# A change to a kernel

A Trainium2 kernel in raw Bass. Each change is traced through the code before it is run; then its result is given, and at the end why.

## The inputs

From the reference program:

~~~python
kernel_name = 'mk_flamingo_gated_d1_seqx_r8_b9fb14'
~~~

The reference program's inputs, by name, type and shape:

~~~text
x: float32 [128, 64, 128]
ctx_1024: float32 [128, 64, 128]
fside_Bx1xSxS2_0: float32 [128, 1, 64, 64]
g_xattn: float32 [1]
g_ffn: float32 [1]
L0_xattn_Wq: float32 [1024, 128]
L0_xattn_Wk: float32 [1024, 128]
L0_xattn_Wv: float32 [1024, 128]
L0_xattn_Wo: float32 [128, 1024]
L0_ffn_Wg: float32 [128, 8]
L0_ffn_bg: float32 [8]
L0_ffn_W1: float32 [8, 128, 256]
L0_ffn_b1: float32 [8, 256]
L0_ffn_W2: float32 [8, 256, 128]
L0_ffn_b2: float32 [8, 128]
~~~

## The kernel

This version passes the check below. Parts that the changes do not touch are left out, as marked.

~~~python
from contextlib import ExitStack
import concourse.bass as bass
from concourse import mybir
F32 = mybir.dt.float32
F16 = mybir.dt.float16
I32 = mybir.dt.int32
ALU = mybir.AluOpType
ACT = mybir.ActivationFunctionType
AX = mybir.AxisListType
B, S, D = 128, 64, 128
H, DV = 16, 64
E, HID = 8, 256
EPS = 1e-5
P = 128
N = 512
NBANK = 8
NSCORE = 2
TILES = B // 2
GT = N // P
GB = N // S
GROUPS = B // GB
JG = H // 2
C = H * DV // P
CL = 4
HC = HID // P
WS = 32.0
NX, NX2, NPB = 4, 2, 3
U = 2 * P
CHUNKS = (4, 4, 4, 3, 1)
ENDS = [sum(CHUNKS[:k + 1]) for k in range(len(CHUNKS))]
CHUNK_OF = [k for k, m in enumerate(CHUNKS) for _ in range(m)]
CAP = [N * m for m in CHUNKS]
MAX_I = max(CAP) // U
MAX_TILES = 4 * max(CHUNKS) + 7
SLOTS_IN = (0, 1, 2, 0, 3)
ROWS = [E * max(CAP[k] for k in range(len(CHUNKS)) if SLOTS_IN[k] == i) + 8 * U for i in range(4)]
ZERO_STEP = 1024
ZEROED = [(i, n) for i in range(4) for n in range(ROWS[i] * D // P // ZERO_STEP)]
UNITS = [k for k, m in enumerate(CHUNKS) for _ in range(4 * m + 7)]
FIRST_UNIT = [UNITS.index(k) for k in range(len(CHUNKS))]
LAST_UNIT = [FIRST_UNIT[k] + UNITS.count(k) - 1 for k in range(len(CHUNKS))]
NW, NR, NG = 6, 3, 4
B1_AT, B2_AT, WPACK = HID + HC * D, HID + HC * D + HC, HID + HC * D + HC + D
W1H_AT, W1L_AT, W2H_AT, W2L_AT = 0, HID, 2 * HID, 2 * HID + HC * D
def unit_steps():
    ready = [GB * (e + 2) + 1 for e in ENDS]
    steps = []
    for n, k in enumerate(UNITS):
        window = ready[k + 1] - ready[k] if k + 1 < len(ready) and ENDS[k] + 2 < GROUPS else 1
        at = ready[k] + (n - FIRST_UNIT[k]) * window // UNITS.count(k)
        steps.append(max(at, steps[-1] + 1) if steps else at)
    return steps
def combine_steps():
    steps = []
    for idx in range(GROUPS * GT):
        at = UNIT_STEP[LAST_UNIT[CHUNK_OF[idx // GT]]] + 5
        steps.append(max(at, steps[-1] + 1) if steps else at)
    return steps
UNIT_STEP = unit_steps()
COMBINE_STEP = combine_steps()
FIRST, LAST = -GB, COMBINE_STEP[-1] + 4
def within(i, n):
    return 0 <= i < n
def unit_at(s):
    return UNIT_STEP.index(s) if s in UNIT_STEP else None
def combine_at(s):
    return COMBINE_STEP.index(s) if s in COMBINE_STEP else None
def three_passes(e, dst, lhs, rhs, start=True, stop=True):
    e.matmul(dst, lhs[0], rhs[0], start=start, stop=False, skip_group_check=True)
    e.matmul(dst, lhs[0], rhs[1], start=False, stop=False, skip_group_check=True)
    return e.matmul(dst, lhs[1], rhs[0], start=False, stop=stop, skip_group_check=True)
def flamingo_block(nc, x, ctx, mask, g_xattn, g_ffn, Wq, Wk, Wv, Wo, Wg, bg, W1, b1, W2, b2, out):
    stack = ExitStack()
    with stack:
        def sb(name, shape, dt=F32):
            return stack.enter_context(nc.sbuf_tensor(name, shape, dt))
        def sem(name):
            return stack.enter_context(nc.semaphore(name))
        ident = sb("ident", [P, P])
        ones16 = sb("ones16", [P, P], F16)
        before16 = sb("before16", [P, P], F16)
        tri = sb("tri", [P, E, E])
        expert_row = sb("expert_row", [P, E])
        pick_no = sb("pick_no", [P, 2])
        tile_no = sb("tile_no", [1, MAX_TILES])
        tile_row = sb("tile_row", [1, MAX_TILES])
        zeros = sb("zeros", [P, N // 2])
        aH, aL = (sb(f"a{p}", [P, H, D], F16) for p in "HL")
        wvH, wvL = (sb(f"wv{p}", [P, 2, C // CL, DV, CL], F16) for p in "HL")
        woH, woL = (sb(f"wo{p}", [P, C, D], F16) for p in "HL")
        wgH, wgL = (sb(f"wg{p}", [P, E], F16) for p in "HL")
        bgrow = sb("bgrow", [P, E])
        gates = sb("gates", [P, 2])
        tanh_gates = sb("tanh_gates", [P, 2])
        out_scale = sb("out_scale", [P, 1])
        x_raw = sb("x_raw", [P, NX, GT, D])
        ctx_raw = sb("ctx_raw", [P, 2, GT, D])
        mask_raw = sb("mask_raw", [P, 2, GB, S])
        stats = sb("stats", [P, 2, GT, 6])
        meanvar = sb("meanvar", [P, 2, GT, 2])
# ... lines 101 to 104 left out
        x2hat = sb("x2hat", [P, 2, GT, D])
        xtH, xtL = (sb(f"xt{p}", [P, 2, N], F16) for p in "HL")
        ctH, ctL = (sb(f"ct{p}", [P, 2, N], F16) for p in "HL")
        qH, qL = (sb(f"q{p}", [P, 2, JG, GB, 2, S], F16) for p in "HL")
        x2 = sb("x2", [P, NX2, GT, D])
        prob = sb("prob", [P, NPB, JG, S])
# ... lines 111 to 137 left out
        slot = sb("slot", [P, GROUPS, 2, GT], I32)
# ... lines 139 to 147 left out
        tile_list = sb("tile_list", [1, 3, 2, MAX_TILES], I32)
        def as_f32(tensor, pattern):
            return tensor.rearrange(pattern).bitcast(F32)
        rows_at = NW * WPACK
        rest = rows_at + NR * 2 * D
        arena = sb("arena", [P, rest + 2 * HC * U + 2 * 2 * D + NG * 2 * D])
# ... lines 154 to 171 left out
        bank = [stack.enter_context(nc.psum_tensor(f"bank{i}", [P, N], F32)) for i in range(NBANK)]
        w_dram = nc.dram_tensor("expert_weights", (E, P, WPACK), F32).ap()
        x2_dram = nc.dram_tensor("x2_rows", (B, S, D), F32).ap()
        slots = [nc.dram_tensor(f"slots{i}", (ROWS[i], D), F32).ap() for i in range(4)]
        s_load = {name: sem(f"loaded_{name}") for name in (
            "Wq", "Wk", "Wv", "Wo", "Wg", "W1", "W2", "bg", "g_xattn", "g_ffn")}
        s_x = [sem(f"loaded_x{i}") for i in range(NX)]
        s_ctx = [sem(f"loaded_ctx{i}") for i in range(2)]
        s_mask = sem("loaded_mask")
        s_place = [[sem(f"placed_v{buf}{g2}") for g2 in range(2)] for buf in range(2)]
        s_w_dram = sem("weights_in_dram")
        s_zeroed = [sem(f"slots_zeroed{i}") for i in range(4)]
        s_x2_out = [sem(f"x2_in_dram{i}") for i in range(2)]
        s_x2_back = [sem(f"x2_back{i}") for i in range(2)]
        s_rows_in = [sem(f"slot_rows_in{i}") for i in range(NR)]
        s_w_in = [sem(f"expert_in{i}") for i in range(NW)]
        s_y_stored = [sem(f"y_stored{i}") for i in range(2)]
        s_store = [sem(f"stored{i}") for i in range(2)]
        s_scatter = [sem(f"scattered{i}") for i in range(2)]
        s_gather = [sem(f"gathered{i}") for i in range(NG)]
        s_wpe, s_xT, s_ctxT, s_x2T = sem("weights_pe"), sem("xT"), sem("ctxT"), sem("x2T")
        s_q, s_v, s_scores, s_pt, s_pv, s_wo = (sem(n) for n in ("q", "v", "scores", "pt", "pv", "wo"))
        s_logit, s_pos, s_slotT, s_hid, s_y = (sem(n) for n in ("logit", "positions", "slotT", "hid", "y"))
        s_wact, s_xT_high, s_ctxT_high = (sem(n) for n in ("weights_high", "xT_high", "ctxT_high"))
        s_q_high, s_v_high, s_exp, s_pt_high, s_pt_out, s_o_high = (
            sem(n) for n in ("q_high", "v_high", "exp", "pt_high", "pt_out", "o_high"))
        s_tanh, s_gate_exp, s_x2T_high, s_slot_high, s_relu, s_hid_high = (
            sem(n) for n in ("tanh", "gate_exp", "x2T_high", "slot_high", "relu", "hid_high"))
        s_wdve, s_scale = sem("weights_low"), sem("out_scale")
        s_xT_low, s_ctxT_low, s_x2T_low = sem("xT_low"), sem("ctxT_low"), sem("x2T_low")
        s_q_low = [sem(f"q_low{i}") for i in range(2)]
        s_v_low, s_max, s_shift, s_sum, s_inv, s_o_low, s_res = (
            sem(n) for n in ("v_low", "max", "shift", "sum", "inverse", "o_low", "residual"))
        s_marked, s_mask_in = sem("score_banks_marked"), sem("mask_in_bank")
        s_ln = [{k: sem(f"ln{w}_{k}") for k in ("stats", "aggr", "var", "shift", "rows")} for w in range(2)]
        s_logit_in, s_gt, s_eq, s_gmax, s_gshift = (sem(n) for n in ("logit_in", "gt", "eq", "gate_max", "gate_shift"))
        s_rank, s_picked, s_onehot, s_weighed, s_pexp, s_psum, s_pinv, s_weight = (
            sem(n) for n in ("rank", "picked", "onehot", "weighed", "pick_exp", "pick_sum", "pick_inv", "pick_weight"))
        s_count_new, s_count, s_place_at, s_slot_of, s_slot_f, s_slot = (
            sem(n) for n in ("count_new", "count", "place_at", "slot_of", "slot_f", "slot"))
        s_over, s_tiles_of, s_tiles_tri, s_tiles_before, s_tiles_to, s_passed, s_expert, s_passed_tiles, s_base, s_start, s_list = (
            sem(n) for n in ("over", "tiles_of", "tiles_tri", "tiles_before", "tiles_to", "passed", "tile_expert", "passed_tiles",
# ... lines 214 to 220 left out
        def q_lowered(g, h):
            return s_q_low[h % 2], g * (H // 2) + h // 2 + 1
        def x_loaded(g):
            return s_x[g % NX], 16 * (g // NX + 1)
        def ctx_loaded(g):
            return s_ctx[g % 2], 16 * (g // 2 + 1)
        def placed(t, g2):
            return s_place[t % 2][g2], 64 * (t // 2 + 1)
        def x2_stored(g):
            return s_x2_out[g % 2], 16 * (g // 2 + 1)
        def scattered(g):
            return s_scatter[g % 2], 16 * 2 * GT * (g // 2 + 1)
        def unit_rows_in(n):
            return s_rows_in[n % NR], 16 * (n // NR + 1)
        def unit_weights_in(n):
            return s_w_in[n % NW], 16 * (n // NW + 1)
        def unit_stored(n):
            return s_y_stored[n % 2], 16 * (n // 2 + 1)
        score_bank, turn = bank[:NSCORE], bank[NSCORE:]
        taken, bank_of = [], {}
        def bk(*name):
            return bank_of[name]
# ... lines 243 to 258 left out
        def take_bank(*name):
            bank_of[name] = turn[len(taken) % len(turn)]
            taken.append(name)
            return evicted(taken[-1 - len(turn)]) if len(taken) > len(turn) else []
        block = stack.enter_context(nc.Block())
        @block.tensor
        def _(pe):
            def transposes(name, g, src, after, count):
                for freed in take_bank(name, g):
                    pe.wait_ge(*freed)
                pe.wait_ge(*after)
                for t in range(GT):
                    last = pe.transpose(bk(name, g)[:, t * P:(t + 1) * P], src[:, t, :], ident[:, :])
                last.then_inc(count, 1)
            def queries(g, h):
                for freed in take_bank("Q", g, h):
                    pe.wait_ge(*freed)
                if h == 0:
                    pe.wait_ge(s_xT_low, g + 1)
                if g == 0 and h % 4 == 0:
                    pe.wait_ge(s_wdve, h // 4 + 1)
                three_passes(pe, bk("Q", g, h)[:, :], (aH[:, h, :], aL[:, h, :]),
                             (xtH[:, g % 2, :], xtL[:, g % 2, :])).then_inc(s_q, 1)
            def values(t, g2):
                g, i = t // GT, t % GT
                for freed in take_bank("V", t, g2):
                    pe.wait_ge(*freed)
                if i == 0:
                    pe.wait_ge(s_ctxT_low, g + 1)
                if t == 0:
                    pe.wait_ge(s_wdve, H // 4 + 2)
                three_passes(pe, bk("V", t, g2)[:, :], [c[:, g % 2, i * P:(i + 1) * P] for c in (ctH, ctL)],
                             [w[:, g2, :, :, :].rearrange("p a d c -> p (a d c)") for w in (wvH, wvL)]).then_inc(s_v, 1)
            def scores(b):
                g, i = b // GB, b % GB
                cols = slice(i * S, (i + 1) * S)
                pe.wait_ge(s_mask_in, b + 1)
                if i == 0:
                    pe.wait_ge(*q_lowered(g, H - 2))
                    pe.wait_ge(*q_lowered(g, H - 1))
                    pe.wait_ge(s_ctxT_low, g + 1)
                dst = score_bank[b % NSCORE]
                for jg in range(JG):
                    lhs = [q[:, g % 2, jg, i, :, :].rearrange("p a q -> p (a q)") for q in (qH, qL)]
                    last = three_passes(pe, dst[:, jg * S:(jg + 1) * S], lhs,
                                        (ctH[:, g % 2, cols], ctL[:, g % 2, cols]), start=False)
                last.then_inc(s_scores, 1)
            def transpose_probs(b):
                for freed in take_bank("PT", b):
                    pe.wait_ge(*freed)
                pe.wait_ge(s_normal, b + 1)
                p = prob[:, b % NPB, :, :].rearrange("p j k -> p (j k)")
                for j in range(4):
                    last = pe.transpose(bk("PT", b)[:, j * P:(j + 1) * P], p[:, j * P:(j + 1) * P], ident[:, :])
                last.then_inc(s_pt, 1)
            def probs_values(b):
                t = b // 2
                for freed in take_bank("PV", b):
                    pe.wait_ge(*freed)
                pe.wait_ge(s_pt_low, b + 1)
                pe.wait_ge(*placed(t, 0))
                pe.wait_ge(*placed(t, 1))
                for c in range(C):
                    cols = slice(c * S, (c + 1) * S)
                    lhs = [v[:, t % 2, b % 2, c // CL, :, :, c % CL].rearrange("p g d -> p (g d)") for v in (vdH, vdL)]
                    last = three_passes(pe, bk("PV", b)[:, cols], lhs, (ptH[:, b % 2, cols], ptL[:, b % 2, cols]))
                last.then_inc(s_pv, 1)
            def project_out(t):
                for freed in take_bank("Wo", t):
                    pe.wait_ge(*freed)
                if t == 0:
                    pe.wait_ge(s_wdve, H // 4 + 4)
                pe.wait_ge(s_o_low, 2 * t + 2)
                for c in range(C):
                    lhs = [o[:, t % 2, c, :, :].rearrange("p b q -> p (b q)") for o in (otH, otL)]
                    last = three_passes(pe, bk("Wo", t)[:, 0:D], lhs, (woH[:, c, :], woL[:, c, :]),
                                        start=(c == 0), stop=(c == C - 1))
                last.then_inc(s_wo, 1)
            def route(g):
                for freed in take_bank("logit", g):
                    pe.wait_ge(*freed)
                if g == 0:
                    pe.wait_ge(s_wdve, H // 4 + 5)
                pe.wait_ge(s_x2T_low, g + 1)
                for t in range(GT):
                    last = three_passes(pe, bk("logit", g)[:, t * E:(t + 1) * E],
                                        [half[:, t * P:(t + 1) * P] for half in (x2tH, x2tL)], (wgH[:, :], wgL[:, :]))
                last.then_inc(s_logit, 1)
            def positions(g):
# ... lines 348 to 364 left out
                pe.matmul(dst[:, 0:GT * E], before16[:, :], chosen.rearrange("p t e -> p (t e)"),
                          start=False, stop=True, skip_group_check=True).then_inc(s_pos, 1)
            def turn_slots(n):
                for freed in take_bank("slotT", n):
                    pe.wait_ge(*freed)
                pe.wait_ge(*unit_rows_in(n))
                for t in range(2):
                    last = pe.transpose(bk("slotT", n)[:, t * P:(t + 1) * P], slot_rows[:, n % NR, t, :], ident[:, :])
                last.then_inc(s_slotT, 1)
            def hidden(n):
                for freed in take_bank("hid", n):
                    pe.wait_ge(*freed)
                pe.wait_ge(*unit_weights_in(n))
                pe.wait_ge(s_slot_low, n + 1)
                w1 = w_ring16[:, n % NW, :]
                for c in range(HC):
                    cols = c * P
                    last = three_passes(pe, bk("hid", n)[:, c * U:(c + 1) * U],
                                        [w1[:, w + cols:w + cols + P] for w in (W1H_AT, W1L_AT)],
                                        [x[:, n % 2, :] for x in (slot_xtH, slot_xtL)])
                last.then_inc(s_hid, 1)
# ... lines 386 to 422 left out
            for s in range(FIRST, LAST):
                g, i = s // GB, s % GB
                sooner = 2 if s < 0 else 0
                if within(g + 1, GROUPS):
                    queries(g + 1, 2 * i)
                if within(s // 2, TILES):
                    values(s // 2, s % 2)
                if within(g + 1, GROUPS):
                    queries(g + 1, 2 * i + 1)
                if i == 0 and within(g - 2, GROUPS):
                    route(g - 2)
                if unit_at(s) is not None:
                    turn_slots(unit_at(s))
                if within(s, B):
                    scores(s)
                if within(s - 2, B):
                    transpose_probs(s - 2)
                if unit_at(s - 1) is not None:
                    hidden(unit_at(s - 1))
                if i == 2 and within(g - 2, GROUPS):
                    positions(g - 2)
                if within(s - 3, B):
                    probs_values(s - 3)
                if s % 2 == 1 and within((s - 5) // 2, TILES):
                    project_out((s - 5) // 2)
                if unit_at(s - 2) is not None:
                    expert_out(unit_at(s - 2))
                if i == 6 and within(g + 2, GROUPS):
                    transposes("xT", g + 2, xhat, (s_ln[0]["rows"], g + 3), s_xT)
                if i == 6 - sooner and within(g + 1, GROUPS):
                    transposes("ctxT", g + 1, ctx_raw[:, (g + 1) % 2], ctx_loaded(g + 1), s_ctxT)
                if i == 7 and within(g - 1, GROUPS):
                    transposes("x2T", g - 1, x2hat[:, (g - 1) % 2], (s_ln[1]["rows"], g), s_x2T)
        @block.scalar
        def _(act):
            def queries_high(g, h):
                act.wait_ge(s_q, g * H + h + 1)
                if h == 0 and g >= 2:
                    act.wait_ge(s_scores, GB * (g - 1))
                if h == 0 and g == 0:
                    act.wait_ge(s_wdve, H // 4 + 5)
                j, h2, g2 = h // 4, h % 4 // 2, h % 2
                act.activation(qH[:, g % 2, 2 * j + g2, :, h2, :], bk("Q", g, h)[:, :].rearrange("p (b q) -> p b q", b=GB),
                               ACT.Copy).then_inc(s_q_high, 1)
            def transposed_high(name, g, high, after, freed, count):
                act.wait_ge(after, g + 1)
                if freed is not None:
                    act.wait_ge(*freed)
                act.activation(high, bk(name, g)[:, :], ACT.Copy).then_inc(count, 1)
            def ln_rows(w, g, src, dst, freed):
                act.wait_ge(s_ln[w]["shift"], g + 1)
                if freed is not None:
                    act.wait_ge(*freed)
                for t in range(GT):
                    last = act.activation(dst[:, t, :], src[:, t, :], ACT.Identity, bias=shift[:, w, t:t + 1],
                                          scale=rstd[:, w, t:t + 1])
                last.then_inc(s_ln[w]["rows"], 1)
            def mask_into_bank(b):
                g, i = b // GB, b % GB
                if b == 0:
                    act.wait_ge(s_marked, 1)
                if i == 0:
                    act.wait_ge(s_mask, 32 * (g + 1))
                if b >= NSCORE:
                    act.wait_ge(s_shift, b - NSCORE + 1)
                act.activation(score_bank[b % NSCORE][:, :].rearrange("p (j k) -> p j k", j=JG),
                               mask_raw[:, g % 2, i, :].unsqueeze(1).to_broadcast([P, JG, S]),
                               ACT.Copy, scale=WS).then_inc(s_mask_in, 1)
            def slots_high(n):
                act.wait_ge(s_slotT, n + 1)
                if n >= 2:
                    act.wait_ge(s_hid, n - 1)
                act.activation(slot_xtH[:, n % 2, :], bk("slotT", n)[:, 0:U], ACT.Copy).then_inc(s_slot_high, 1)
            def hidden_relu(n):
                act.wait_ge(s_hid, n + 1)
                if n >= 2:
                    act.wait_ge(s_hid_low, n - 1)
                for c in range(HC):
                    cols = slice(c * U, (c + 1) * U)
                    last = act.activation(hid[:, n % 2, cols], bk("hid", n)[:, cols], ACT.Relu,
                                          bias=w_ring[:, n % NW, B1_AT + c:B1_AT + c + 1], scale=1.0 / WS)
                last.then_inc(s_relu, 1)
            def hidden_high(n):
                act.wait_ge(s_relu, n + 1)
                if n >= 2:
                    act.wait_ge(s_y, n - 1)
                act.activation(hidH[:, n % 2, :], hid[:, n % 2, :], ACT.Copy).then_inc(s_hid_high, 1)
            def expert_weights_high(what, at, half):
                some = slice(half * E // 2, (half + 1) * E // 2)
                act.wait_ge(s_load[what], 16)
                act.activation(halves16[:, some, at:at + HID], raw[:, some, :], ACT.Copy, scale=WS).then_inc(s_wact, 1)
            ln_rows(0, 0, x_raw[:, 0], xhat[:, :, :], None)
            for n in range(H // 4):
                act.wait_ge(s_wpe, n + 1)
                act.activation(aH[:, 4 * n:4 * n + 4, :].rearrange("p h d -> p (h d)"), bk("weights", n)[:, :],
                               ACT.Copy, scale=WS).then_inc(s_wact, 1)
            for n in range(2):
                at = H // 4 + n
                act.wait_ge(s_wpe, at + 1)
                act.activation(wvH[:, :, n, :, :], bk("weights", at)[:, :].rearrange("p (c g d) -> p g d c", c=CL, g=2),
                               ACT.Copy, scale=WS).then_inc(s_wact, 1)
            for n in range(2):
                at = H // 4 + 2 + n
                act.wait_ge(s_wpe, at + 1)
                act.activation(woH[:, 4 * n:4 * n + 4, :], bk("weights", at)[:, :].rearrange("p (c d) -> p c d", c=4),
                               ACT.Copy, scale=WS).then_inc(s_wact, 1)
            act.wait_ge(s_load["Wg"], 16)
            act.activation(wgH[:, :], wg_raw, ACT.Copy, scale=WS).then_inc(s_wact, 1)
            transposed_high("xT", 0, xtH[:, 0, :], s_xT, None, s_xT_high)
            for s in range(FIRST, LAST):
                g, i = s // GB, s % GB
                sooner = 2 if s < 0 else 0
                if within(g + 1, GROUPS):
                    queries_high(g + 1, 2 * i)
                if within(s // 2, TILES):
                    t, g2 = s // 2, s % 2
                    act.wait_ge(s_v, s + 1)
                    if t:
                        act.wait_ge(*placed(t - 1, g2))
                    act.activation(vH[:, g2, :, :, :].rearrange("p a d c -> p (a d c)"), bk("V", t, g2)[:, :],
                                   ACT.Copy).then_inc(s_v_high, 1)
                if within(s - 1, B):
                    p = prob[:, (s - 1) % NPB, :, :]
                    act.wait_ge(s_shift, s)
                    act.activation(p, p, ACT.Exp, scale=1.0 / WS).then_inc(s_exp, 1)
                if within(s + 1, B):
                    mask_into_bank(s + 1)
                if within(g + 1, GROUPS):
                    queries_high(g + 1, 2 * i + 1)
                if unit_at(s) is not None:
                    slots_high(unit_at(s))
                if within(s - 2, B):
                    b = s - 2
                    act.wait_ge(s_pt, b + 1)
                    if b >= 2:
                        act.wait_ge(s_pv, b - 1)
                    act.activation(ptH[:, b % 2, :], bk("PT", b)[:, :], ACT.Copy).then_inc(s_pt_high, 1)
                    if b >= 2:
                        act.wait_ge(s_pt_low, b - 1)
                    act.activation(pt[:, b % 2, :], bk("PT", b)[:, :], ACT.Copy).then_inc(s_pt_out, 1)
                if unit_at(s - 1) is not None:
                    hidden_relu(unit_at(s - 1))
                if within(s - 3, B):
                    b = s - 3
                    t = b // 2
# ... lines 568 to 570 left out
                    act.activation(otH[:, t % 2, :, b % 2, :], bk("PV", b)[:, :].rearrange("p (c q) -> p c q", c=C),
                                   ACT.Copy).then_inc(s_o_high, 1)
                if unit_at(s - 1) is not None:
                    hidden_high(unit_at(s - 1))
# ... lines 575 to 599 left out
        def _(dve):
            def weights_low(n, dst, src, high):
                dve.wait_ge(s_wact, n + 1)
                dve.scalar_tensor_tensor(dst, src, WS, high, ALU.mult, ALU.subtract).then_inc(s_wdve, 1)
            def ln_stats(w, g, src, after):
                if g:
                    dve.wait_ge(s_ln[w]["rows"], g)
                dve.wait_ge(*after)
                for t in range(GT):
                    last = dve.bn_stats(stats[:, w, t, :], src[:, t, :])
                last.then_inc(s_ln[w]["stats"], 1)
            def ln_aggr(w, g):
                dve.wait_ge(s_ln[w]["stats"], g + 1)
                for t in range(GT):
                    last = dve.bn_aggr(meanvar[:, w, t, :], stats[:, w, t, :])
                last.then_inc(s_ln[w]["aggr"], 1)
            def ln_var(w, g):
                dve.wait_ge(s_ln[w]["aggr"], g + 1)
                dve.tensor_scalar(rstd[:, w], meanvar[:, w, :, 1], EPS, None, ALU.add).then_inc(s_ln[w]["var"], 1)
            def ln_shift(w, g):
                dve.wait_ge(s_rstd[w], g + 1)
                if g:
                    dve.wait_ge(s_ln[w]["rows"], g)
                dve.scalar_tensor_tensor(shift[:, w], meanvar[:, w, :, 0], -1.0, rstd[:, w], ALU.mult,
                                         ALU.mult).then_inc(s_ln[w]["shift"], 1)
            def queries_low(g, h):
                dve.wait_ge(s_q_high, g * H + h + 1)
                j, h2, g2 = h // 4, h % 4 // 2, h % 2
                at = (slice(None), g % 2, 2 * j + g2, slice(None), h2, slice(None))
                dve.tensor_tensor(qL[at], bk("Q", g, h)[:, :].rearrange("p (b q) -> p b q", b=GB), qH[at],
                                  ALU.subtract).then_inc(s_q_low[h % 2], 1)
            def transposed_low(name, g, low, high, after, count):
                dve.wait_ge(after, g + 1)
                dve.tensor_tensor(low, bk(name, g)[:, :], high, ALU.subtract).then_inc(count, 1)
            def softmax_src(b):
                return score_bank[b % NSCORE][:, :].rearrange("p (j k) -> p j k", j=JG)
            def experts_ranked(g):
                dve.wait_ge(s_logit, g + 1)
                if g == 0:
                    dve.wait_ge(s_load["bg"], 16)
                if g >= 1:
                    dve.wait_ge(s_eq, g)
                    dve.wait_ge(s_gshift, g)
                    dve.wait_ge(s_weighed, g)
                dve.scalar_tensor_tensor(logit[:, :, :], bk("logit", g)[:, 0:GT * E].rearrange("p (t e) -> p t e", t=GT),
                                         1.0 / WS, bgrow[:, :].unsqueeze(1).to_broadcast([P, GT, E]), ALU.mult,
                                         ALU.add).then_inc(s_logit_in, 1)
                lj = logit[:, :, :].unsqueeze(2).to_broadcast([P, GT, E, E])
                li = logit[:, :, :].unsqueeze(3).to_broadcast([P, GT, E, E])
# ... lines 649 to 655 left out
                dve.tensor_tensor(expo[:, :, :], logit[:, :, :], logit_max[:, :].unsqueeze(2).to_broadcast([P, GT, E]),
                                  ALU.subtract).then_inc(s_gshift, 1)
            def experts_picked(g):
                k = CHUNK_OF[g]
                first = g == ENDS[k] - CHUNKS[k]
                dve.wait_ge(s_above, g + 1)
                dve.tensor_reduce(rank[:, :, :], above[:, :, :, :], AX.X, ALU.add).then_inc(s_rank, 1)
                dve.wait_ge(s_rank, g + 1)
                if g >= 1:
# ... lines 665 to 674 left out
                chosen = picked16[:, g % 2].rearrange("p t e -> p e t")
                dve.tensor_reduce(count_new[:, :], chosen, AX.X, ALU.add).then_inc(s_count_new, 1)
                dve.wait_ge(s_onehot, g + 1)
                dve.wait_ge(s_gate_exp, g + 1)
# ... lines 679 to 683 left out
                else:
                    dve.tensor_tensor(count16[:, g % 2, :], count16[:, (g - 1) % 2, :], count_new[:, :],
                                      ALU.add).then_inc(s_count, 1)
                dve.wait_ge(s_weighed, g + 1)
                dve.tensor_reduce(pick_exp[:, :, :], weighed[:, :, :, :], AX.X, ALU.add).then_inc(s_pexp, 1)
                dve.wait_ge(s_pexp, g + 1)
                dve.tensor_tensor(pick_sum[:, :], pick_exp[:, 0, :], pick_exp[:, 1, :], ALU.add).then_inc(s_psum, 1)
                dve.wait_ge(s_psum, g + 1)
                dve.reciprocal(pick_inv[:, :], pick_sum[:, :]).then_inc(s_pinv, 1)
# ... lines 693 to 698 left out
            def slots_found(g):
                k = CHUNK_OF[g]
                dve.wait_ge(s_pos, g + 1)
                dve.scalar_tensor_tensor(place_at[:, :, :], expert_row[:, :].unsqueeze(1).to_broadcast([P, GT, E]),
                                         float(CAP[k]), bk("positions", g)[:, 0:GT * E].rearrange("p (t e) -> p t e", t=GT),
                                         ALU.mult, ALU.add).then_inc(s_place_at, 1)
                if g + 1 == ENDS[k]:
                    most = CAP[k] // U
# ... lines 707 to 714 left out
                dve.wait_ge(s_slot_of, g + 1)
                dve.tensor_reduce(slot_f[:, :, :], slot_of[:, :, :, :], AX.X, ALU.add).then_inc(s_slot_f, 1)
                dve.wait_ge(s_slot_f, g + 1)
                dve.tensor_copy(slot[:, g], slot_f[:, :, :]).then_inc(s_slot, 1)
            def tiles_listed(k):
                most, n = CAP[k] // U, UNITS.count(k)
                if k >= 3:
                    dve.wait_ge(*unit_stored(LAST_UNIT[k - 3]))
                dve.wait_ge(s_over, k + 1)
                dve.tensor_reduce(tiles_of[:, :], over[:, :, 0:most], AX.X, ALU.add).then_inc(s_tiles_of, 1)
                dve.wait_ge(s_tiles_of, k + 1)
                dve.tensor_tensor(tiles_tri[:, :, :], tri[0:1, :, :], tiles_of[:, :].unsqueeze(1).to_broadcast([1, E, E]),
                                  ALU.mult).then_inc(s_tiles_tri, 1)
                dve.wait_ge(s_tiles_tri, k + 1)
                dve.tensor_reduce(tiles_before[:, :], tiles_tri[:, :, :], AX.X, ALU.add).then_inc(s_tiles_before, 1)
                dve.wait_ge(s_tiles_before, k + 1)
                dve.tensor_tensor(tiles_to[:, :], tiles_before[:, :], tiles_of[:, :], ALU.add).then_inc(s_tiles_to, 1)
                dve.wait_ge(s_tiles_to, k + 1)
                dve.tensor_tensor(passed[:, 0:n, :], tiles_to[:, :].unsqueeze(1).to_broadcast([1, n, E]),
                                  tile_no[:, 0:n].unsqueeze(2).to_broadcast([1, n, E]), ALU.is_le).then_inc(s_passed, 1)
                dve.wait_ge(s_passed, k + 1)
                dve.tensor_reduce(tile_expert[:, 0:n], passed[:, 0:n, :], AX.X, ALU.add).then_inc(s_expert, 1)
                dve.wait_ge(s_expert, k + 1)
                dve.tensor_tensor(passed[:, 0:n, :], passed[:, 0:n, :],
                                  tiles_of[:, :].unsqueeze(1).to_broadcast([1, n, E]), ALU.mult).then_inc(s_passed_tiles, 1)
                dve.wait_ge(s_passed_tiles, k + 1)
                dve.tensor_reduce(tile_base[:, 0:n], passed[:, 0:n, :], AX.X, ALU.add).then_inc(s_base, 1)
                dve.wait_ge(s_base, k + 1)
                dve.scalar_tensor_tensor(tile_start[:, 0:n], tile_base[:, 0:n], -float(U), tile_row[:, 0:n], ALU.mult,
                                         ALU.add).then_inc(s_start, 1)
                dve.wait_ge(s_start, k + 1)
                dve.scalar_tensor_tensor(tile_list[:, k % 3, 0, 0:n], tile_expert[:, 0:n], float(CAP[k]),
# ... lines 747 to 765 left out
            for s in range(FIRST, LAST):
                g, i = s // GB, s % GB
                sooner = 2 if s < 0 else 0
                pg, ph = (s - 1) // GB, (s - 1) % GB
                was_sooner = 2 if s - 1 < 0 else 0
                if s % 2 == 0 and within((s - 6) // 2, TILES):
# ... lines 772 to 775 left out
                    if ri == 0 and rg >= NX2:
                        dve.wait_ge(*x2_stored(rg - NX2))
                        dve.wait_ge(s_ln[1]["rows"], rg - NX2 + 1)
                    if ri == 0:
                        dve.wait_ge(*x_loaded(rg))
                    dve.wait_ge(s_wo, t + 1)
                    dve.scalar_tensor_tensor(x2[:, rg % NX2, ri, :], bk("Wo", t)[:, 0:D], out_scale[:, 0:1],
                                             x_raw[:, rg % NX, ri, :], ALU.mult, ALU.add).then_inc(s_res, 1)
                if ph == 7 and within(pg - 1, GROUPS):
                    transposed_low("x2T", pg - 1, x2tL[:, :], x2tH[:, :], s_x2T_high, s_x2T_low)
                if ph == 6 and within(pg + 2, GROUPS):
                    transposed_low("xT", pg + 2, xtL[:, pg % 2, :], xtH[:, pg % 2, :], s_xT_high, s_xT_low)
                if ph == 6 - was_sooner and within(pg + 1, GROUPS):
                    transposed_low("ctxT", pg + 1, ctL[:, (pg + 1) % 2, :], ctH[:, (pg + 1) % 2, :],
                                   s_ctxT_high, s_ctxT_low)
                if within(g + 1, GROUPS):
                    queries_low(g + 1, 2 * i)
                if within(s // 2, TILES):
                    t, g2 = s // 2, s % 2
                    dve.wait_ge(s_v_high, s + 1)
                    dve.tensor_tensor(vL[:, g2, :, :, :].rearrange("p a d c -> p (a d c)"), bk("V", t, g2)[:, :],
                                      vH[:, g2, :, :, :].rearrange("p a d c -> p (a d c)"),
                                      ALU.subtract).then_inc(s_v_low, 1)
                if unit_at(s - 3) is not None:
                    n = unit_at(s - 3)
                    dve.wait_ge(s_y, n + 1)
                    if n >= 2:
                        dve.wait_ge(*unit_stored(n - 2))
                    dve.scalar_tensor_tensor(y_rows[:, n % 2], bk("y", n)[:, 0:2 * D].rearrange("p (t d) -> p t d", t=2),
                                             1.0 / WS, w_ring[:, n % NW, B2_AT:B2_AT + D].unsqueeze(1).to_broadcast([P, 2, D]), ALU.mult,
                                             ALU.add).then_inc(s_y_out, 1)
                if within(s - 1, B):
                    b = s - 1
                    dve.wait_ge(s_exp, b + 1)
                    if b >= NPB:
                        dve.wait_ge(s_inv, b - NPB + 1)
                    dve.tensor_reduce(row_sum[:, b % NPB, :], prob[:, b % NPB, :, :], AX.X, ALU.add).then_inc(s_sum, 1)
                if within(g + 1, GROUPS):
                    queries_low(g + 1, 2 * i + 1)
                if unit_at(s) is not None:
                    n = unit_at(s)
                    dve.wait_ge(s_slot_high, n + 1)
                    dve.tensor_tensor(slot_xtL[:, n % 2, :], bk("slotT", n)[:, 0:U], slot_xtH[:, n % 2, :],
                                      ALU.subtract).then_inc(s_slot_low, 1)
                if within(s, B):
                    dve.wait_ge(s_scores, s + 1)
# ... lines 822 to 830 left out
                if within(s, B):
# ... lines 832 to 834 left out
                    dve.tensor_tensor(prob[:, s % NPB, :, :], softmax_src(s),
                                      row_max[:, s % NPB, :].unsqueeze(2).to_broadcast([P, JG, S]),
                                      ALU.subtract).then_inc(s_shift, 1)
                if combine_at(s - 2) is not None:
                    idx = combine_at(s - 2)
# ... lines 840 to 843 left out
                    dve.scalar_tensor_tensor(acc, got[:, idx % NG, 0, :], pick_weight[:, cg, 0, ct:ct + 1], acc, ALU.mult,
                                             ALU.add).then_inc(s_first, 1)
                if within(s - 3, B):
                    b = s - 3
                    t = b // 2
                    dve.wait_ge(s_o_high, b + 1)
                    dve.tensor_tensor(otL[:, t % 2, :, b % 2, :], bk("PV", b)[:, :].rearrange("p (c q) -> p c q", c=C),
                                      otH[:, t % 2, :, b % 2, :], ALU.subtract).then_inc(s_o_low, 1)
                if combine_at(s - 2) is not None:
                    idx = combine_at(s - 2)
# ... lines 854 to 856 left out
                    dve.scalar_tensor_tensor(acc, got[:, idx % NG, 1, :], pick_weight[:, cg, 1, ct:ct + 1], acc, ALU.mult,
                                             ALU.add).then_inc(s_both, 1)
                if s == 1:
                    dve.wait_ge(s_tanh, 1)
# ... lines 861 to 895 left out
        def _(pool):
            def reciprocal_root(w, g):
                pool.wait_ge(s_ln[w]["var"], g + 1)
                pool.tensor_tensor(rstd[:, w], rstd[:, w], minus_half[:, :], ALU.pow).then_inc(s_rstd[w], 1)
            def scatter(g, t, pick):
                k = CHUNK_OF[g]
                if t == 0 and pick == 0:
                    pool.wait_ge(s_slot, g + 1)
                    if g == ENDS[k] - CHUNKS[k]:
# ... lines 905 to 907 left out
                        else:
                            pool.wait_ge(s_zeroed[SLOTS_IN[k]], 16 * sum(1 for i, _ in ZEROED if i == SLOTS_IN[k]))
                pool.indirect_dma_start(slots[SLOTS_IN[k]], bass.IndirectOffsetOnAxis(ap=slot[:, g, pick, t:t + 1], axis=0),
                                        x2hat[:, g % 2, t, :],
                                        None).then_inc(s_scatter[g % 2], 16)
            def gather(idx, pick):
                g, t = idx // GT, idx % GT
                k = CHUNK_OF[g]
                if pick == 0:
                    if idx >= NG:
                        pool.wait_ge(s_both, idx - NG + 1)
                    if g == ENDS[k] - CHUNKS[k] and t == 0:
                        pool.wait_ge(*unit_stored(LAST_UNIT[k] - 1))
                        pool.wait_ge(*unit_stored(LAST_UNIT[k]))
                pool.indirect_dma_start(got[:, idx % NG, pick, :], None, slots[SLOTS_IN[k]],
                                        bass.IndirectOffsetOnAxis(ap=slot[:, g, pick, t:t + 1], axis=0)
                                        ).then_inc(s_gather[idx % NG], 16)
            pool.memset(ident[:, :], 0.0).then_inc(s_zero, 1)
            pool.wait_ge(s_zero, 1)
            pool.affine_select(out=ident[:, :], in_=ident[:, :], compare_op=ALU.not_equal, fill=1.0, base=0,
                               pattern=[[-1, P]], channel_multiplier=1).then_inc(s_ident, 1)
            pool.memset(tri[:, :, :], 1.0).then_inc(s_one, 1)
            pool.wait_ge(s_one, 1)
            pool.affine_select(out=tri[:, :, :], in_=tri[:, :, :], compare_op=ALU.is_gt, fill=0.0, base=0,
                               pattern=[[1, E], [-1, E]], channel_multiplier=0).then_inc(s_tri, 1)
            pool.memset(minus_half[:, :], -0.5).then_inc(s_half, 1)
            pool.memset(vdH[:, :, :, :, :, :, :], 0.0).then_inc(s_vzero, 1)
            pool.memset(vdL[:, :, :, :, :, :, :], 0.0).then_inc(s_vzero, 1)
            pool.memset(zeros[:, :], 0.0).then_inc(s_vzero, 1)
            pool.wait_ge(s_half, 1)
            reciprocal_root(0, 0)
            pool.memset(ones16[:, :], 1.0).then_inc(s_one, 1)
            pool.wait_ge(s_one, 2)
            pool.affine_select(out=before16[:, :], in_=ones16[:, :], compare_op=ALU.is_gt, fill=0.0, base=0,
                               pattern=[[1, P]], channel_multiplier=-1)
            for e in range(E):
                pool.memset(expert_row[:, e:e + 1], float(e))
            pool.memset(pick_no[:, 0:1], 0.0)
            pool.memset(pick_no[:, 1:2], 1.0).then_inc(s_tables, 1)
            pool.iota(tile_row[:, :], pattern=[[U, MAX_TILES]], base=0, channel_multiplier=0,
                      allow_small_or_imprecise_dtypes=True)
            pool.iota(tile_no[:, :], pattern=[[1, MAX_TILES]], base=0, channel_multiplier=0,
                      allow_small_or_imprecise_dtypes=True).then_inc(s_tables, 1)
            for s in range(FIRST, LAST):
                g, i = s // GB, s % GB
                sooner = 2 if s < 0 else 0
                if unit_at(s - 2) is not None:
# ... lines 955 to 958 left out
                    pool.tensor_tensor(hidL[:, n % 2, :], hid[:, n % 2, :], hidH[:, n % 2, :],
                                       ALU.subtract).then_inc(s_hid_low, 1)
                if within(s - 2, B):
                    b = s - 2
                    pool.wait_ge(s_pt_high, b + 1)
                    pool.wait_ge(s_pt_out, b + 1)
                    pool.tensor_tensor(ptL[:, b % 2, :], pt[:, b % 2, :], ptH[:, b % 2, :],
                                       ALU.subtract).then_inc(s_pt_low, 1)
                if within(s - 1, B):
                    b = s - 1
# ... lines 969 to 976 left out
                if i == 0 and within(g - 2, GROUPS):
# ... lines 978 to 984 left out
                    pool.tensor_tensor(above[:, :, :, :], above[:, :, :, :], same[:, :, :, :],
                                       ALU.add).then_inc(s_above, 1)
                if 3 <= i < 3 + GT and within(g - 2, GROUPS):
                    scatter(g - 2, i - 3, 0)
# ... lines 989 to 993 left out
        def _(sp):
            def load_x(g):
                if g >= NX:
                    sp.wait_ge(s_res, GT * (g - NX + 1))
                sp.dma_start(x_raw[:, g % NX, :, :],
                             x[GB * g:GB * (g + 1)].rearrange("(t b) q d -> (b q) t d", b=2)).then_inc(s_x[g % NX], 16)
            def load_ctx(g):
                if g >= 2:
                    sp.wait_ge(s_ctxT, g - 1)
                sp.dma_start(ctx_raw[:, g % 2, :, :],
                             ctx[GB * g:GB * (g + 1)].rearrange("(t b) q d -> (b q) t d", b=2)).then_inc(s_ctx[g % 2], 16)
            def load_mask(g):
                if g >= 2:
                    sp.wait_ge(s_mask_in, GB * (g - 1))
                if g >= 1:
                    sp.wait_ge(s_mask, 32 * g)
                for half in range(2):
                    sp.dma_start(mask_raw[half * S:(half + 1) * S, g % 2, :, :],
                                 mask[GB * g:GB * (g + 1), 0].rearrange("b q k -> q b k")).then_inc(s_mask, 16)
            def put_x2(g):
                sp.wait_ge(s_res, GT * (g + 1))
                sp.dma_start(x2_dram[GB * g:GB * (g + 1)].rearrange("(t b) q d -> (b q) t d", b=2),
                             x2[:, g % NX2]).then_inc(s_x2_out[g % 2], 16)
            def get_x2(g):
                if g >= 2:
                    sp.wait_ge(s_store[g % 2], 16 * (g // 2))
                sp.wait_ge(*x2_stored(g))
                sp.dma_start(x2_back[:, g % 2],
                             x2_dram[GB * g:GB * (g + 1)].rearrange("(t b) q d -> (b q) t d", b=2)
                             ).then_inc(s_x2_back[g % 2], 16)
            def store(g):
                sp.wait_ge(s_both, GT * (g + 1))
                sp.dma_start(out[GB * g:GB * (g + 1)].rearrange("(t b) q d -> (b q) t d", b=2),
                             x2_back[:, g % 2]).then_inc(s_store[g % 2], 16)
            def listed(n, what, top):
                k = UNITS[n]
                j = n - FIRST_UNIT[k]
                return sp.value_load(tile_list[0:1, k % 3, what, j:j + 1], min_val=0, max_val=top)
            def slots_at(n):
                k = UNITS[n]
                at = listed(n, 0, ROWS[SLOTS_IN[k]] - U)
                return slots[SLOTS_IN[k]][bass.ds(at, U), :].rearrange("(t p) d -> p t d", p=P)
            def load_unit(n):
# ... lines 1037 to 1049 left out
                sp.dma_start(w_ring[:, n % NW, :].unsqueeze(1),
                             w_dram[bass.ds(e, 1)].rearrange("e p f -> p e f")).then_inc(s_w_in[n % NW], 16)
            def store_unit(n):
                sp.wait_ge(s_y_out, n + 1)
                sp.dma_start(slots_at(n), y_rows[:, n % 2]).then_inc(s_y_stored[n % 2], 16)
            def load(name, dst, src):
                sp.dma_start(dst, src).then_inc(s_load[name], 16)
# ... lines 1057 to 1071 left out
            for s in range(FIRST, LAST):
# ... lines 1073 to 1080 left out
                if within(s // 2, TILES):
# ... lines 1082 to 1087 left out
                    for src, dst in ((vH, vdH), (vL, vdL)):
                        for b2_ in range(2):
                            sp.dma_start(dst[g2 * S:(g2 + 1) * S, t % 2, b2_, :, g2].rearrange("p a d c -> p a (d c)"),
                                         src[b2_ * S:(b2_ + 1) * S, g2].rearrange("p a d c -> p a (d c)")
                                         ).then_inc(s_place[t % 2][g2], 16)
                if within(s, len(ZEROED)):
                    k, n = ZEROED[s]
# ... lines 1095 to 1098 left out
                if within(s, E):
                    sp.dma_start(w_dram[s, :, B1_AT:B1_AT + HC], b1[s].rearrange("(c p) -> p c", p=P),
                                 allow_slow_non_contiguous=True).then_inc(s_w_dram, 16)
                    sp.dma_start(w_dram[s, :, B2_AT:B2_AT + D],
                                 b2[s].unsqueeze(0).to_broadcast([P, D])).then_inc(s_w_dram, 16)
# ... lines 1104 to 1122 left out
_INS = ["x", "ctx_1024", "fside_Bx1xSxS2_0", "g_xattn", "g_ffn", "L0_xattn_Wq", "L0_xattn_Wk",
        "L0_xattn_Wv", "L0_xattn_Wo", "L0_ffn_Wg", "L0_ffn_bg", "L0_ffn_W1", "L0_ffn_b1",
        "L0_ffn_W2", "L0_ffn_b2"]
def kernel(**inputs):
# ... lines 1127 to 1132 left out
    for name in _INS:
        a = _np.ascontiguousarray(inputs[name])
        arrays[f"in_{name}"] = a
        args.append(nc.dram_tensor(f"in_{name}", a.shape, _mybir.dt.from_np(a.dtype), kind="ExternalInput").ap())
    out = nc.dram_tensor("out_x", (B, S, D), F32, kind="ExternalOutput").ap()
# ... lines 1138 to 1141 left out
~~~

## The check

Each version is built for the chip and then run in the instruction-level simulator with its race detector on. The run must end, and the outputs must be finite and agree with the reference within bounds. A version can fail by a data race, a semaphore race, a deadlock, NaN or inf, wrong values, a read of memory that it has not written, or a refusal by the build. The simulator fills memory that was never written with NaN and refuses most reads of bytes that still belong to an earlier tile.

## Change 1, to the kernel above

~~~diff
--- before.py
+++ after.py
@@ -920,7 +920,7 @@
                         pool.wait_ge(*unit_stored(LAST_UNIT[k] - 1))
                         pool.wait_ge(*unit_stored(LAST_UNIT[k]))
                 pool.indirect_dma_start(got[:, idx % NG, pick, :], None, slots[SLOTS_IN[k]],
-                                        bass.IndirectOffsetOnAxis(ap=slot[:, g, pick, t:t + 1], axis=0)
+                                        bass.IndirectOffsetOnAxis(ap=slot[:, g, pick, t:t + 1], axis=0), compute_op=ALU.add
                                         ).then_inc(s_gather[idx % NG], 16)
             pool.memset(ident[:, :], 0.0).then_inc(s_zero, 1)
             pool.wait_ge(s_zero, 1)
~~~

### Trace

1. One hunk, in `gather(idx, pick)` on the Pool queue: `pool.indirect_dma_start(got[:, idx % NG, pick, :], None, slots[SLOTS_IN[k]], ...)` gains `compute_op=ALU.add`. It touches the SBUF destination `got` (NG = 4 slots, 2 picks), the DRAM source `slots[...]`, the index AP `slot[:, g, pick, t:t + 1]` and the semaphore `s_gather[idx % NG]`. Shapes, indices and the increment of 16 are unchanged. No instruction is added or removed.

2. Is the new operand legal for this engine and memory? The Trainium skill, "DMA: Bandwidth & Descriptors", states that per-element accumulate during a DMA belongs to the software-generated path issued from GpSimd. This DMA is issued by `pool`. The destination is SBUF, not PSUM, and no transpose is combined with the add. `slots` is F32. The arena term `NG * 2 * D` = 4 × 2 × 128 = 1024 fp32 elements matches `got` as [P, 4, 2, 128], so no cast appears. The hardware rule is met. The page does not say which keyword names the builder accepts.

3. What does the add do to the destination? The same page says an accumulating DMA reads its destination and writes it later. Before the change `got[:, idx % NG, pick, :]` was only written by the gather. After it, each gather is a read of `got` followed by a write of old value plus gathered row. The read is new, so the earlier writer of those bytes matters.

4. Who writes `got` before the first gather? The printed uses of the name are three:
   - the gather itself;
   - `dve.scalar_tensor_tensor(acc, got[:, idx % NG, 0, :], pick_weight[:, cg, 0, ct:ct + 1], acc, ...)`, a read;
   - the matching read of `got[:, idx % NG, 1, :]` that increments `s_both`.

   The Pool preamble is printed in full. It sets `ident`, `tri`, `minus_half`, `vdH`, `vdL`, `zeros`, `rstd` (through `reciprocal_root(0, 0)`), `ones16`, `before16`, `expert_row`, `pick_no`, `tile_row` and `tile_no`. It does not set `got`. The list `ZEROED` indexes the four DRAM `slots` tensors by `ROWS[i]`, which are the source side of this DMA.

5. The definition of `got` and the staging views such as `raw` and `halves16` (lines 154 to 171) are left out, so any overlap between them is not traced.

6. First trips, by hand. GROUPS = 128 / 8 = 16 and GT = 4, so idx runs from 0 to 63.
   - idx 0: g = 0, t = 0, k = 0, slot 0. `idx >= NG` is false, so there is no `s_both` wait. ENDS[0] − CHUNKS[0] = 0, so it waits on `unit_stored`. Chunk 0 has 4 × 4 + 7 = 23 units and LAST_UNIT[0] = 22: n = 21 gives `s_y_stored[1]` ≥ 176, n = 22 gives `s_y_stored[0]` ≥ 192.
   - Those waits order the source rows only. The DMA then reads `got[:, 0, 0, :]`, 128 partitions × 512 bytes, which no printed line has written under that name.
   - Pick 1 does the same on `got[:, 0, 1, :]`, and idx 1, 2, 3 on slots 1, 2, 3.

   Eight gathers read a destination with no printed writer, whatever the timing.

7. Middle and last trips, if the run went on.
   - idx 4: slot 0, waits `s_both` ≥ 1. It adds its rows onto idx 0's rows, since nothing printed clears the slot in between.
   - idx 32: g = 8, slot 0, `s_both` ≥ 29. The slot holds the sum of nine gathers (0, 4, …, 32).
   - idx 63: g = 15, slot 3, `s_both` ≥ 60. The slot holds sixteen gathers.

   Even from a zero start, every tile from idx 4 on would feed `acc` with other tokens' expert outputs. From a NaN start the NaN stays in the slot and, unless a check stops the read of it, passes through `acc` to `out`.

8. Does the new read race? The previous write of slot `idx % NG` is gather idx − 4. The vector engine's combine reads that data, behind waits in left-out lines 840 to 843 and 854 to 856, and then increments `s_both`. The printed `pool.wait_ge(s_both, idx - NG + 1)` stands ahead of both picks. Pick 0 and pick 1 address disjoint 512-byte halves of a slot, so the two accumulates in flight share no bytes. The page's warning on duplicate indices concerns scatter destinations, and here each partition's destination row is named once. The printed lines show no unordered pair.

9. Semaphore counts: `s_gather[idx % NG]` still gains 16 per DMA, 32 per idx. No wait target moves, and memory use is unchanged, so neither a hang nor a space refusal follows from the hunk.

10. Ranking. The version cannot give the reference values: the accumulation across trips in step 7 holds on every schedule. Earlier still comes step 6, where gather (0, 0) reads `got[:, 0, 0, :]` before any printed write. That read should be stopped as a read of unwritten memory. If the simulator lets the accumulate read through, NaN stays in the slot. If the bytes hold finite leftovers from setup staging, wrong values result. The forecast is the unwritten read at the first gather.

Verdict before the run: it reads memory that it has not written, or goes out of bounds (chance of passing: 2 in 100).

### Result

The version read memory that it had not written, or went out of bounds.

~~~text
RuntimeError: Attempt to read data for sbuf tensor arena (id: 88) accessed memory that's uninitialized
~~~

## Trying a fix

Step 6 of the trace found it: gather (0, 0) with `compute_op=ALU.add` reads unwritten `got[:, 0, 0, :]`, likely the message's uninitialized bytes of `arena`, sized with `NG * 2 * D`. Step 7 shows that one initial clearing is too little: the repair must zero the slot for every idx, before both picks.

~~~diff
--- before.py
+++ after.py
@@ -190,4 +190,5 @@
         s_scatter = [sem(f"scattered{i}") for i in range(2)]
         s_gather = [sem(f"gathered{i}") for i in range(NG)]
+        s_got_zeroed = sem("got_zeroed")
         s_wpe, s_xT, s_ctxT, s_x2T = sem("weights_pe"), sem("xT"), sem("ctxT"), sem("x2T")
         s_q, s_v, s_scores, s_pt, s_pv, s_wo = (sem(n) for n in ("q", "v", "scores", "pt", "pv", "wo"))
@@ -920,4 +921,7 @@
                         pool.wait_ge(*unit_stored(LAST_UNIT[k] - 1))
                         pool.wait_ge(*unit_stored(LAST_UNIT[k]))
+                if pick == 0:
+                    pool.memset(got[:, idx % NG, :, :], 0.0).then_inc(s_got_zeroed, 1)
+                    pool.wait_ge(s_got_zeroed, idx + 1)
                 pool.indirect_dma_start(got[:, idx % NG, pick, :], None, slots[SLOTS_IN[k]],
                                         bass.IndirectOffsetOnAxis(ap=slot[:, g, pick, t:t + 1], axis=0), compute_op=ALU.add
~~~

Each slot is zeroed after `s_both` has freed it, and both gathers are issued after the memset completes, so zero plus the row equals the row. `s_got_zeroed` rises by one per idx up to 64 and adds one semaphore. The remaining risks are the left-out calls, which likely issue pick 0 first in idx order, and an overlap of `got` with setup staging, which the `unit_stored` waits likely order. Chance of passing: 88 in 100.

The patched version passed the check.

The run confirms that clearing the slot for every idx ends the refused read and gives values within bounds; it was not run on a chip. The patch cures the fault and keeps the add, though only onto zeros, and makes Pool wait for a memset per idx. "before both picks" is one way: clearing each half before its own pick would do. The try guessed at the left-out call order. No other printed gather needs mending.

## Why change 1 failed

The rule comes from the Trainium skill, "DMA: Bandwidth & Descriptors": an accumulating DMA reads its destination before it writes it. The `unit_stored` waits order the source rows in `slots`, not the contents of `got`. Before the change the gather only overwrote `got`, and that protected these lines.

A chip would be harmed too (not run): the add would take in whatever the bytes held, and each later gather would add onto earlier tokens' rows.

The trace in hindsight. Steps 3, 4, 6 and 7 decided it, and they hold: the add reads `got`, no printed line writes it first, and nothing printed clears it between trips.

Several steps rested on left-out lines. Steps 4 and 6 saw only the printed uses of `got`; its definition and the calls of `gather` are not printed. Step 2 inferred the shape and dtype of `got` from the arena term. Step 7 took the path from `acc` to `out` as given. Step 8 relied on the combine's unprinted waits and on pick 0 being issued before pick 1.

The failing run settles that the builder accepts `compute_op`, and that the read is refused rather than passed on as NaN. It also makes an overlap with setup staging over all of `got` unlikely. The patched version passed with the add in place. The sum across trips in step 7 was not run by itself, since the patch clears the slot for every idx.

To carry over. When a DMA gains an accumulate operation, treat its destination as a new read: find who writes those bytes before the first trip, and, where the old sum must not carry over, who resets the slot before each reuse.
